# A change to a kernel

A Trainium2 kernel in raw Bass. Each change is traced through the code before it is run; then its result is given, and at the end why.

## The inputs

The reference program's inputs, by name, type and shape:

~~~text
L0_attn_x: float32 [4, 256, 256]
L0_attn_norm1_w: float32 [256]
L0_attn_left_W: float32 [256, 256]
L0_attn_left_b: float32 [256]
L0_attn_right_W: float32 [256, 256]
L0_attn_right_b: float32 [256]
L0_attn_conv_w: float32 [4, 256]
L0_attn_conv_b: float32 [256]
L0_attn_ga_W: float32 [256, 256]
L0_attn_ga_b: float32 [256]
L0_attn_gx_W: float32 [256, 256]
L0_attn_gx_b: float32 [256]
L0_attn_a_param: float32 [256]
L0_attn_out_W: float32 [256, 256]
L0_attn_out_b: float32 [256]
L0_attn_norm2_w: float32 [256]
L0_attn_up1_W: float32 [256, 768]
L0_attn_up1_b: float32 [768]
L0_attn_up2_W: float32 [256, 768]
L0_attn_up2_b: float32 [768]
L0_attn_down_W: float32 [768, 256]
L0_attn_down_b: float32 [256]
L0_ffn_gate_w: float32 [256, 8]
L0_ffn_w1: float32 [8, 256, 1024]
L0_ffn_b1: float32 [8, 1024]
L0_ffn_w2: float32 [8, 1024, 256]
L0_ffn_b2: float32 [8, 256]
L0_c: float32 [4, 256]
L0_wmod: float32 [256, 1536]
~~~

## The kernel

This version passes the check below. Parts that the changes do not touch are left out, as marked.

~~~python
from contextlib import ExitStack
import concourse.bass as bass
from concourse import mybir
ALU = mybir.AluOpType
ACT = mybir.ActivationFunctionType
F32 = mybir.dt.float32
F32R = mybir.dt.float32r
I32 = mybir.dt.int32
BF16 = mybir.dt.bfloat16
P = 128
HT = 512
CAP = 320
class Order:
    def __init__(self):
        self.filled, self.drained, self.at, self.next = [0] * 8, [0] * 8, {}, 0
    def take(self, key, drains=1, bank=None):
        b = self.next if bank is None else bank
        self.next = (b + 1) % 8
        self.filled[b] += 1
        self.at[key] = (b, self.filled[b], self.drained[b])
        self.drained[b] += drains
    def loop(self, key, bank):
        self.at[key] = (bank, self.filled[bank], self.drained[bank])
class Steps:
    def __init__(self, engine, sem):
        self.engine, self.sem, self.n = engine, sem, 0
    def mark(self, ins):
        ins.then_inc(self.sem, 1)
        self.n += 1
        return self.n
    def need(self, n):
        self.engine.wait_ge(self.sem, n)
    def link(self, ins):
        self.need(self.mark(ins))
def adaln_block(nc, I, out):
    B, S, D = I["L0_attn_x"].shape
    H = I["L0_attn_left_W"].shape[1]
    F = I["L0_attn_up1_W"].shape[1]
    _, E = I["L0_ffn_gate_w"].shape
    FE = I["L0_ffn_w1"].shape[2]
    T = B * S
    NH = T // HT
    TT = T // P
    TH = HT // P
    BH = HT // S
    KD, KH, KF, KE = D // P, H // P, F // P, FE // P
    TAPS = I["L0_attn_conv_w"].shape[0]
    PAD = TAPS - 1
# ... lines 49 to 57 left out
    order = Order()
    for key in ["cT", "mod_a", ("xh", 0, 0), ("xh", 0, 1), ("ms", 0), "vec", ("rb", 0), ("xh", 1, 0), ("xh", 1, 1)]:
        order.take(key, drains=2 if key[0] in ("xh", "rb") else 1)
    def take_side(side, hf):
        for m in range(KH):
            order.take((side, hf, m), drains=2 if side == "right" else 1)
# ... lines 64 to 66 left out
    order.take(("rb", 1), drains=2)
# ... lines 68 to 71 left out
    def take_out(hf):
        for dt in range(KD):
            order.take(("out", hf, dt))
# ... lines 75 to 77 left out
    for key in ["mod_b", "gb", "b1"]:
        order.take(key)
    take_gates(1)
# ... lines 81 to 86 stand in the diff
    def take_down(hf):
        for dt in range(KD):
            order.take(("down", hf, dt))
    def take_x2t(hf):
        for p in range(2):
            order.take(("x2t", hf, p), drains=2)
    def take_xh2(hf):
        for dt in range(KD):
            order.take(("xh2", hf, dt), drains=2)
# ... lines 96 to 98 left out
    def take_h2t(hf):
        for p in range(2):
            order.take(("h2t", hf, p))
# ... lines 102 to 107 left out
    order.take(("ms2", 1))
    take_up(0, 3)
    order.take(("rb2", 1), drains=2)
    take_up(0, 4)
    for dt in range(KD):
        order.take(("xr", 1, dt))
    take_up(0, 5)
    take_up(1, 0)
    take_down(0)
# ... lines 117 to 139 stand in the diff
    for j in range(4):
        order.loop(("s1", j), j)
        order.loop(("rest", j), 4 + j)
    ctx = ExitStack()
    with ctx:
        sem = lambda n: ctx.enter_context(nc.semaphore(n))
        bank = [ctx.enter_context(nc.psum_tensor(f"bank{b}", [P, HT], F32)) for b in range(8)]
        filled = [sem(f"bank_filled{b}") for b in range(8)]
        drained = [sem(f"bank_drained{b}") for b in range(8)]
        SA, CA, GA, SB, CB, GB = range(6)
        top = [(nc.sbuf_base + 31) // 32 * 32]
        def at(name, off, shape, dt=F32):
# ... lines 152 to 156 left out
        def new(name, shape, dt=F32):
            n = 4
            for s in shape:
                n *= s
            return at(name, region(n), shape, dt)
        ident = new("ident", [P])
# ... lines 163 to 167 left out
        mod = new("mod", [2 * 5, B])
# ... lines 169 to 172 left out
        gate_w = new("gate_w", [KD, E])
        b2_row = new("b2_row", [D])
        stat = new("stat", [TT, 6])
        mv = new("mv", [TT, 2])
        std = new("std", [TT])
        rstd = new("rstd", [TT])
        rms = new("rms", [2, TH])
        rinv = new("rinv", [2, TH])
        before = new("before", [E, E])
        earlier, all_ones = new("earlier", [P], BF16), new("all_ones", [P], BF16)
        sel_16 = new("sel_16", [TT, E], BF16)
        slot_base = new("slot_base", [E])
        overflow = new("overflow", [1], I32)
        slot_a, slot_b = new("slot_a", [TT], I32), new("slot_b", [TT], I32)
        EXTRA = E + 2
        DX = D + EXTRA
        blank = new("blank", [(CAP + P - 1) // P, EXTRA])
# ... lines 190 to 195 stand in the diff
        o_n = top[0]
        n_hi = new("n_hi", [KD, T], F32R)
        n_lo = new("n_lo", [KD, T], F32R)
# ... lines 199 to 202 left out
        raw_a = new("raw_a", [len(first), KD, D])
# ... lines 204 to 221 left out
        HB = HT * 4
# ... lines 223 to 239 left out
        xhat2 = at("xhat2", o_t + 10 * HB, [TH, D])
# ... lines 241 to 246 left out
        w1_hi, w1_lo, w2_hi, w2_lo = [], [], [], []
# ... lines 248 to 272 left out
        ones = small[:, 0:1]
# ... lines 274 to 276 left out
        def M(which, dt, b):
            return mod[:, 2 * which + dt, b:b + 1]
# ... lines 279 to 284 left out
        vec_in, c_in, ffn_in = sem("vec_in"), sem("c_in"), sem("ffn_in")
# ... lines 286 to 293 left out
        mv_done, std_done, xhat_done = sem("mv_done"), sem("std_done"), sem("xhat_done")
# ... lines 295 to 300 left out
        x2_done = sem("x2_done")
        h2_hi, h2_lo = sem("h2_hi"), sem("h2_lo")
        top_done, exp_done = sem("top_done"), sem("exp_done")
# ... lines 304 to 315 left out
        w1_hi_done, w1_lo_done, w2_hi_done, w2_lo_done = sem("w1_hi_done"), sem("w1_lo_done"), sem("w2_hi_done"), sem("w2_lo_done")
        raw1_in, raw2_in = sem("raw1_in"), sem("raw2_in")
        e1_hi_done, e1_lo_done = sem("e1_hi_done"), sem("e1_lo_done")
        e2_hi_done, e2_lo_done = sem("e2_hi_done"), sem("e2_lo_done")
        eg_hi_done, eg_lo_done = sem("eg_hi_done"), sem("eg_lo_done")
        stored = sem("stored")
# ... lines 322 to 327 stand in the diff
            return ((m[0], n[0]), (m[0], n[1]), (m[1], n[0]))
        x_rows = nc.dram_tensor("x_rows", (E * T, DX), F32, kind="Internal").ap()
        gb_table = nc.dram_tensor("gb_table", (B, D), F32, kind="Internal").ap()
# ... lines 331 to 341 left out
        def _(sp):
# ... lines 343 to 369 left out
            sp.dma_start(by_expert[:, 0:CAP, 0:D],
                         xr[0:CAP].rearrange("(e c) d -> e c d", e=1).to_broadcast([E, CAP, D])).then_inc(rows_filled, 16)
            sp.dma_start(out_rows[T:T + CAP], xr[0:CAP]).then_inc(spare_in, 16)
            sp.wait_ge(blank_done, 2)
            for k in range(ST):
                n = P if k < ST - 1 else LAST
                sp.dma_start(by_expert[:, k * P:k * P + n, D:DX].rearrange("e p d -> p e d"),
                             blank[0:n, k:k + 1, :].to_broadcast([n, E, EXTRA])).then_inc(blank_in, 16)
# ... lines 378 to 380 left out
            sp.dma_start(gb_table, c_row[0:B, :]).then_inc(table_in, 16)
            sp.wait_ge(table_in, 16)
            sp.dma_start(gbb[:].rearrange("p b d -> p (b d)"),
                         gb_table.rearrange("(o b) d -> o (b d)", o=1).to_broadcast([P, B * D])).then_inc(gbb_in, 16)
# ... lines 385 to 438 left out
        def _(pe):
            def begin(key):
                b, _, need = order.at[key]
                if need:
                    pe.wait_ge(drained[b], need)
                return b, bank[b]
            def end(ins, b):
                ins.then_inc(filled[b], 1)
            def until_drained(key, times=1):
                b, _, before_ = order.at[key]
                pe.wait_ge(drained[b], before_ + times)
# ... lines 450 to 492 left out
            pe.wait_ge(xhat_done, 1)
# ... lines 494 to 501 left out
            pe.wait_ge(xhat_done, 2)
# ... lines 503 to 516 left out
            def side(name, n, hf):
                until_drained(("rb", hf), 2)
# ... lines 519 to 521 left out
            def stay_busy(key, w, n):
                b, ps = begin(key)
                for k in range(n):
                    ins = nc.tensor.matmul(ps[:], w[:, 0:P], w[:, 0:HT], start=True, stop=True)
                end(ins, b)
# ... lines 527 to 553 left out
            b, ps = begin("gb")
            for k in range(KD):
                ins = nc.tensor.matmul(ps[0:B, 0:D], cT[:, k, :], wmod_gb[:, k, :], start=(k == 0), stop=(k == KD - 1))
            end(ins, b)
            pe.wait_ge(ffn_in, 16 * 3)
            transposes("b1", lambda j: rows_e[0:E * KE, :], 1, E * KE)
            gates(1)
            pe.wait_ge(a_in[4], 16)
# ... lines 562 to 567 stand in the diff
                pe.wait_ge(n_lo_done, KD * (hf + 1))
                product(("up1", hf, m), wm(0, KD)(m), split_of(n_hi, n_lo, hf), KD)
                product(("up2", hf, m), wm(1, KD)(m), split_of(n_hi, n_lo, hf), KD)
            def down(hf, dts=range(KD)):
                wm_ready(3)
                pe.wait_ge(v_hi_done, KF * (hf + 1))
                pe.wait_ge(v_lo_done, KF * (hf + 1))
                for dt in dts:
                    product(("down", hf, dt), wm(2, KF)(dt), split_of(v_hi, v_lo, hf), KF)
            def to_tokens(key, hf, src):
                for p in range(2):
                    b, ps = begin((key, hf, p))
                    for q in range(2):
                        for dt in range(KD):
# ... lines 582 to 603 stand in the diff
                sel = sel_16
                b, ps = begin(("places", hf))
                t0 = hf * TH
                nc.tensor.matmul(ps[:, 0:TH * E], earlier[:], sel[:, t0:t0 + TH, :].rearrange("p t e -> p (t e)"), start=True, stop=False)
                nc.tensor.matmul(ps[:, TH * E:(TH + 1) * E], all_ones[:], sel[:, t0 + TH - 1, :], start=False, stop=False)
                for t in range(t0 + TH - 1):
                    a = max(t + 1 - t0, 0)
                    n = TH + 1 - a
                    ins = nc.tensor.matmul(ps[:, a * E:(a + n) * E].rearrange("p (t e) -> p t e", e=E), all_ones[:],
# ... lines 613 to 619 stand in the diff
                end(ins, b)
            def second_biases(hf):
                until_drained(("cwT", hf))
                for p in range(2):
                    b, ps = begin(("b2", hf, p))
                    for q in range(2):
                        t = hf * TH + 2 * p + q
                        ins = nc.tensor.matmul(ps[:, q * D:(q + 1) * D], cwT[0:E, t * P:(t + 1) * P], b2_row[0:E, :], start=True, stop=True)
                    end(ins, b)
# ... lines 629 to 637 left out
            x_blocks("xr", 1, x_tok)
            up(0, 5)
            up(1, 0)
# ... lines 641 to 665 stand in the diff
            def all_experts():
                pe.wait_ge(h2_hi, NH * KD)
                pe.wait_ge(h2_lo, NH * KD)
# ... lines 669 to 699 left out
            def first_layer(e):
                s = e % 2
                pe.wait_ge(w1_hi_done, e + 1)
# ... lines 703 to 743 left out
        def _(act):
            def full(key):
                b, n, _ = order.at[key]
                act.wait_ge(filled[b], n)
                return b, bank[b]
            def until_drained(key, times=1):
                b, _, before_ = order.at[key]
                act.wait_ge(drained[b], before_ + times)
# ... lines 752 to 762 left out
            def ln_root(n):
                hf = (n - 1) % NH
                act.wait_ge(mv_done, n)
                nc.scalar.activation(std[:, hf * TH:(hf + 1) * TH], mv[:, hf * TH:(hf + 1) * TH, 1], ACT.Sqrt,
                                     bias=eps_ln).then_inc(std_done, 1)
# ... lines 768 to 782 left out
            act.dma_start(rows_e[0:E * KE, :], I["L0_ffn_b1"].rearrange("e (k p) -> (e k) p", p=P)).then_inc(ffn_in, 16)
            act.dma_start(gate_w[:], packed(I["L0_ffn_gate_w"])).then_inc(ffn_in, 16)
            act.dma_start(b2_row[0:E, :], I["L0_ffn_b2"]).then_inc(ffn_in, 16)
# ... lines 786 to 791 left out
            until_drained("vec")
            act.wait_ge(lru_done, 1)
            def right(hf, m):
                n = hf * KH + m
                b, ps = full(("right", hf, m))
                nc.scalar.activation(rbuf[:, n, :, PAD:], ps[:].rearrange("p (b s) -> p b s", b=BH), ACT.Identity,
                                     bias=C("right_b", m)).then_inc(drained[b], 1)
                nc.scalar.activation(u[:, m, hs[hf]], ps[:], ACT.Identity, bias=lru[:, 7, m:m + 1],
                                     scale=C("conv_w", PAD * KH + m)).then_inc(drained[b], 1)
            def left(hf):
                for m in range(KH):
                    b, ps = full(("left", hf, m))
                    nc.scalar.activation(gel[:, m, hs[hf]], ps[:], ACT.Gelu, bias=C("left_b", m)).then_inc(drained[b], 1)
            def gate_functions(hf, m):
                for g, bias in enumerate(("ga_b", "gx_b")):
                    b, ps = full(("gate", hf, m, g))
                    nc.scalar.activation(tmp[:, 4 * g + hf * KH + m, :], ps[:], ACT.Sigmoid, bias=C(bias, m)).then_inc(drained[b], 1)
            def decays(hf):
                for k in range(hf * KH, (hf + 1) * KH):
                    m = k % KH
                    until_drained(("gate", hf, m, 0))
                    nc.scalar.activation(tmp[:, 8 + k, :], tmp[:, k, :], ACT.Exp, scale=lru[:, 5, m:m + 1]).then_inc(lru_out, 1)
                    act.wait_ge(lru_out, 2 * k + 1)
                    nc.scalar.activation(tmp[:, k, :], tmp[:, k, :], ACT.Tanh, scale=lru[:, 6, m:m + 1]).then_inc(lru_out, 1)
# ... lines 816 to 819 left out
            def keep_x(hf):
                for dt in range(KD):
                    b, ps = full(("xr", hf, dt))
                    nc.scalar.activation(xT[:, dt, hs[hf]], ps[:], ACT.Copy).then_inc(drained[b], 1)
# ... lines 824 to 843 left out
            def v_hi_of(n):
                until_drained(("up2", n // KF, n % KF))
                nc.scalar.activation(v_hi[:, n % KF, hs[n // KF]], v_tile[n % 4], ACT.Copy).then_inc(v_hi_done, 1)
            def up_gelu(n):
                b, ps = full(("up1", n // KF, n % KF))
                if n >= 4:
                    until_drained(("up2", (n - 4) // KF, (n - 4) % KF))
                nc.scalar.activation(g_tile[n % 4], ps[:], ACT.Gelu, bias=C("up1_b", n % KF)).then_inc(drained[b], 1)
                if n >= 1:
                    v_hi_of(n - 1)
            def keep_x2(hf):
                for p in range(2):
                    until_drained(("x2t", hf, p))
                    b, ps = full(("x2t", hf, p))
                    nc.scalar.activation(x2_tok[:, hf * TH + 2 * p:hf * TH + 2 * p + 2, :], ps[:].rearrange("p (q d) -> p q d", q=2),
                                         ACT.Copy).then_inc(drained[b], 1)
            def keep_h2(hf):
# ... lines 861 to 869 stand in the diff
                nc.scalar.activation(cwT[0:E, hs[hf]], ps[0:E, :], ACT.Copy).then_inc(drained[b], 1)
            def keep_biases(hf):
                for p in range(2):
                    b, ps = full(("b2", hf, p))
                    nc.scalar.activation(biases[:, hf * TH + 2 * p:hf * TH + 2 * p + 2, :], ps[:].rearrange("p (q d) -> p q d", q=2),
                                         ACT.Copy).then_inc(drained[b], 1)
            def w1_hi_of(e):
                act.wait_ge(raw1_in, (e + 1) * 16)
                nc.scalar.activation(w1_hi[e % 2][:], e_raw1[:].rearrange("p (k n) -> p k n", k=KD), ACT.Copy).then_inc(w1_hi_done, 1)
# ... lines 879 to 881 left out
            for n in range(NH * KF):
# ... lines 883 to 893 left out
                if n == KF:
                    w1_hi_of(0)
                if n == KF + 3:
                    ln_root(3)
# ... lines 898 to 912 stand in the diff
            def all_experts():
                b, n, _ = order.at[("busy", 2)]
                act.wait_ge(filled[b], n)
                for hf in range(NH):
                    for dt in range(KD):
                        nc.scalar.activation(n_hi[:, dt, hs[hf]], hT[:, dt, hs[hf]], ACT.Copy).then_inc(h2_hi, 1)
                act.wait_ge(rest_done, TT // 2)
                with act.Fori(0, E) as e:
# ... lines 921 to 924 left out
                    for n in range(NH * KE):
# ... lines 926 to 929 left out
                        nc.scalar.activation(g_raw[:, n % 4, :], bank[b][:], ACT.Gelu,
                                             bias=b1_now[:, f:f + 1]).then_inc(drained[b], 1)
# ... lines 932 to 936 left out
            def x_hi(e):
                for dt in range(KD):
                    b, base, _ = order.at[("rest", dt)]
                    act.wait_ge(filled[b], e + base + 1)
                    nc.scalar.activation(xe_hi[e % 2][:, dt, :], bank[b][:, 0:CAP], ACT.Copy).then_inc(xe_hi_done, 1)
            def own_gelu(e, f):
# ... lines 943 to 947 left out
                nc.scalar.activation(own_raw[:, f % 4, :], bank[b][:, 0:CAP], ACT.Gelu, bias=b1c[:, g:g + 1]).then_inc(drained[b], 1)
# ... lines 949 to 970 left out
        def _(dve):
            st = Steps(dve, dve_step)
            def full(key):
                b, n, _ = order.at[key]
                dve.wait_ge(filled[b], n)
                return b, bank[b]
            def until_drained(key, times=1):
                b, _, before_ = order.at[key]
                dve.wait_ge(drained[b], before_ + times)
# ... lines 980 to 986 left out
            dve.sem_inc(g_free, 4)
# ... lines 988 to 1038 left out
            def modulate(key, hf, scale, shift):
                for dt in range(KD):
                    b, ps = full((key, hf, dt))
                    for q in range(BH):
                        bb = hf * BH + q
                        nc.vector.tensor_scalar(hT[:, dt, bb * S:(bb + 1) * S], ps[:, q * S:(q + 1) * S],
                                                M(scale, dt, bb), M(shift, dt, bb), ALU.mult, ALU.add).then_inc(drained[b], 1)
# ... lines 1046 to 1050 left out
            def rms_inverse(key, hf, n):
                until_drained(key)
                nc.vector.reciprocal(rinv[:, hf, :], rms[:, hf, :]).then_inc(rinv_done, 1)
            def rms_apply(key, hf, src, w):
                b, ps = full(key)
                for dt in range(KD):
                    until_drained((src[0], hf, dt), src[1])
                for dt in range(KD):
                    ins = nc.vector.scalar_tensor_tensor(out=xn[:, dt, hs[hf]], in0=hT[:, dt, hs[hf]], scalar=C(w, dt), in1=ps[:],
                                                         op0=ALU.mult, op1=ALU.mult)
                    ins.then_inc(drained[b], 1)
                until_drained(key, 2)
            def rms_lo(key, hf, n):
                b, _, _ = order.at[key]
                for dt in range(KD):
                    dve.wait_ge(n_hi_done, KD * (n - 1) + dt + 1)
                    ins = nc.vector.tensor_tensor(n_lo[:, dt, hs[hf]], xn[:, dt, hs[hf]], n_hi[:, dt, hs[hf]].bitcast(F32), ALU.subtract)
                    ins.then_inc(n_lo_done, 1)
            rms_inverse(("ms", 0), 0, 1)
            ln_apply(x_tiles(1), xhat, 2).then_inc(xhat_done, 1)
            until_drained("vec")
# ... lines 1072 to 1075 left out
            nc.vector.tensor_tensor(lru[:, 7, :], lru[:, 0, :], cols[:, row["conv_b"]:row["conv_b"] + KH], ALU.add).then_inc(lru_done, 1)
            def conv(n):
                hf, m = n // KH, n % KH
                until_drained(("right", hf, m), 2)
                for k in range(PAD):
                    ins = nc.vector.scalar_tensor_tensor(
# ... lines 1082 to 1092 left out
            def m_lo(n):
                dve.wait_ge(wm_hi_done, len(done_m) + 1)
                nc.vector.tensor_tensor(wm_lo[:, n], raw_m[:, n], wm_hi[:, n].bitcast(F32), ALU.subtract).then_inc(wm_lo_done, 1)
# ... lines 1096 to 1107 left out
            def inputs(hf):
                for k in range(hf * KH, (hf + 1) * KH):
                    until_drained(("gate", hf, k % KH, 1))
                    last = st.mark(nc.vector.tensor_tensor(u_of(k), u[:, k % KH, hs[k // KH]], tmp[:, 4 + k, :], ALU.mult))
                return last
            def recur(k):
# ... lines 1114 to 1121 left out
                until_drained(("left", k // KH, k % KH))
                nc.vector.tensor_tensor(y_all[:, k % KH, hs[k // KH]], gel[:, k % KH, hs[k // KH]], u_of(k), ALU.mult).then_inc(y_done, 1)
            def x1_of(hf):
                for dt in range(KD):
                    b, ps = full(("out", hf, dt))
                    nc.vector.scalar_tensor_tensor(out=hT[:, dt, hs[hf]], in0=ps[:], scalar=C("out_b", dt), in1=hT[:, dt, hs[hf]],
                                                   op0=ALU.add, op1=ALU.add).then_inc(drained[b], 1)
            ready = inputs(0)
            conv(2)
            conv(3)
# ... lines 1132 to 1138 stand in the diff
            nc.vector.tensor_copy(b1c[:], ps[:, 0:E * KE]).then_inc(drained[b], 1)
            st.need(ready)
            recur(0)
# ... lines 1142 to 1151 left out
            bounded(c_row[0:B, :], bound_tmp[0:B, 0, :], bound_tmp[0:B, 1, :])
            dve.sem_inc(gb_bounded, 1)
            def v_of(n):
                hf, m = n // KF, n % KF
                until_drained(("up1", hf, m))
                b, ps = full(("up2", hf, m))
                if n >= 4:
# ... lines 1159 to 1166 stand in the diff
                    until_drained(("down", hf, dt))
                    for q in range(BH):
                        bb = hf * BH + q
                        xs = xT[:, dt, bb * S:(bb + 1) * S]
                        ins = nc.vector.scalar_tensor_tensor(out=xs, in0=tmp[:, 2 + dt, q * S:(q + 1) * S], scalar=M(GA, dt, bb), in1=xs,
                                                             op0=ALU.mult, op1=ALU.add)
                        ins.then_inc(x2_done if q else x2_half, 1)
            def x2_tiles(hf):
                tiles = []
                for p in range(2):
                    b, ps = full(("x2t", hf, p))
                    tiles += [(hf * TH + 2 * p + q, ps[:, q * D:(q + 1) * D]) for q in range(2)]
                return tiles
            def second_norm(hf):
                tiles = x2_tiles(hf)
                ln_apply(tiles, xhat2, hf + 3, [order.at[("x2t", hf, p)][0] for p in range(2)], first=hf * TH)
# ... lines 1183 to 1202 stand in the diff
                beats = rank_tmp[:, 0:half].rearrange("p (t e o) -> p t e o", t=TH, e=E)
                ties = rank_tmp[:, half:2 * half].rearrange("p (t e o) -> p t e o", t=TH, e=E)
                st.mark(nc.vector.tensor_tensor(beats, other, mine, ALU.is_gt))
                st.link(nc.vector.tensor_tensor(ties, other, mine, ALU.is_equal))
                dve.wait_ge(ident_done, 3)
                st.link(nc.vector.tensor_tensor(ties, ties, before[:].rearrange("p (t e) o -> p t e o", t=1).to_broadcast([P, TH, E, E]), ALU.mult))
                st.link(nc.vector.tensor_tensor(beats, beats, ties, ALU.add))
                rank = rt[:, 2, ts, :]
                st.link(nc.vector.tensor_reduce(rank, beats, mybir.AxisListType.X, ALU.add))
# ... lines 1212 to 1218 stand in the diff
                nc.vector.tensor_tensor(rt[:, 5, ts, :], rt[:, 3, ts, :], across(big[:, ts]), ALU.mult).then_inc(top_done, 1)
            def slots(hf):
                ts = slice(hf * TH, (hf + 1) * TH)
                b, ps = full(("places", hf))
                if hf == NH - 1:
                    most = small[:, 32:33]
                    st.link(nc.vector.tensor_reduce(most, ps[:, TH * E:(TH + 1) * E], mybir.AxisListType.X, ALU.max))
                    nc.vector.tensor_scalar(overflow[:], most, float(CAP), None, ALU.is_gt).then_inc(overflow_done, 1)
                slot, sel = rt[:, 7, ts, :], rt[:, 6, ts, :]
                st.need(slot_base_ready)
                nc.vector.tensor_tensor(slot, ps[:, 0:TH * E].rearrange("p (t e) -> p t e", e=E),
                                        slot_base[:].rearrange("p (t e) -> p t e", t=1).to_broadcast([P, TH, E]), ALU.add).then_inc(drained[b], 1)
                until_drained(("places", hf))
                st.link(nc.vector.tensor_tensor(slot, slot, sel, ALU.mult))
                st.mark(nc.vector.tensor_reduce(high[:, ts], slot, mybir.AxisListType.X, ALU.max))
                st.link(nc.vector.tensor_reduce(both[:, ts], slot, mybir.AxisListType.X, ALU.add))
                nc.vector.scalar_tensor_tensor(out=slot_a[:, ts], in0=both[:, ts], scalar=-1.0, in1=high[:, ts], op0=ALU.add, op1=ALU.subtract).then_inc(slots_done, 1)
                nc.vector.tensor_scalar(slot_b[:, ts], high[:, ts], -1.0, None, ALU.add).then_inc(slots_done, 1)
            def w1_lo_of(e):
                dve.wait_ge(w1_hi_done, e + 1)
                nc.vector.tensor_tensor(w1_lo[e % 2][:], e_raw1[:].rearrange("p (k n) -> p k n", k=KD), w1_hi[e % 2][:].bitcast(F32),
                                        ALU.subtract).then_inc(w1_lo_done, 1)
            def w2_lo_of(e):
                dve.wait_ge(w2_hi_done, e + 1)
                nc.vector.tensor_tensor(w2_lo[e % 2][:], e_raw2[:].rearrange("p (k n) -> p k n", k=KE), w2_hi[e % 2][:].bitcast(F32),
# ... lines 1244 to 1249 stand in the diff
                    rms_inverse(("ms2", 1), 1, 4)
                if n == 3:
                    rms_apply(("rb2", 1), 1, ("out", 1), "norm2_w")
                    m_lo(2)
                if n == 4:
                    rms_lo(("rb2", 1), 1, 2)
            until_drained(("xr", 0, 0))
# ... lines 1257 to 1282 stand in the diff
                    until_drained(("b2", hf, k))
                    until_drained(("h2t", hf, k))
                    until_drained(("x2t", hf, 1), 2)
                    if p == 0:
                        dve.wait_ge(gbb_in, 16)
                    g = gbb[:, 2 * p * P // S:2 * p * P // S + 1, :].to_broadcast([P, 2, D])
                    bits = biases[:, 2 * p:2 * p + 2, :]
                    st.link(nc.vector.tensor_tensor(bits, bits, h2_rows[:, 2 * p:2 * p + 2, 0:D], ALU.add))
                    st.link(nc.vector.tensor_tensor(bits, bits, g, ALU.mult))
                    nc.vector.tensor_tensor(x2_tok[:, 2 * p:2 * p + 2, :], x2_tok[:, 2 * p:2 * p + 2, :], bits, ALU.add).then_inc(rest_done, 1)
# ... lines 1293 to 1295 left out
            with dve.If(ov == 0):
                def x_lo(e):
                    for dt in range(KD):
                        b, base, _ = order.at[("rest", dt)]
                        dve.wait_ge(xe_hi_done, e * KD + dt + 1)
                        nc.vector.tensor_tensor(xe_lo[e % 2][:, dt, :], bank[b][:, 0:CAP], xe_hi[e % 2][:, dt, :].bitcast(F32), ALU.subtract).then_inc(xe_lo_done, 1)
                def own_lo_of(e, f):
                    dve.wait_ge(own_hi_done, e * KE + f + 1)
                    nc.vector.tensor_tensor(own_lo[e % 2][:, f, :], own_raw[:, f % 4, :], own_hi[e % 2][:, f, :].bitcast(F32), ALU.subtract).then_inc(own_lo_done, 1)
                def keep_y(e, k):
# ... lines 1306 to 1313 left out
                    nc.vector.scalar_tensor_tensor(out=y_tok[e % 2][0:n, k, :], in0=bank[b][0:n, 0:D], scalar=meta[0:n, e, k, e:e + 1],
                                                   in1=gb_rows[e % 2][0:n, k, :], op0=ALU.mult, op1=ALU.mult).then_inc(drained[b], 1)
# ... lines 1316 to 1332 left out
            with dve.Else():
                st.n = at_branch
                nc.vector.memset(acc[:], 0.0).then_inc(acc_turn, 1)
                for hf in range(NH):
                    for dt in range(KD):
                        dve.wait_ge(h2_hi, hf * KD + dt + 1)
                        nc.vector.tensor_tensor(n_lo[:, dt, hs[hf]], hT[:, dt, hs[hf]], n_hi[:, dt, hs[hf]].bitcast(F32), ALU.subtract).then_inc(h2_lo, 1)
                with dve.Fori(0, E) as e:
                    for n in range(NH * KE):
                        hf, f = n // KE, n % KE
                        dve.wait_ge(eg_hi_done, e * NH * KE + n + 1)
                        nc.vector.tensor_tensor(g_lo[:, f, hs[hf]], g_raw[:, n % 4, :], g_hi[:, f, hs[hf]].bitcast(F32), ALU.subtract).then_inc(eg_lo_done, 1)
                        dve.wait_ge(eg_lo_done, e * NH * KE + n + 1)
                        dve.sem_inc(g_free, 1)
                    for t8 in range(TT):
# ... lines 1348 to 1350 left out
                        nc.vector.scalar_tensor_tensor(out=acc[:, t8, :], in0=bank[b][:, 0:D], scalar=rt[:, 5, t8, bass.ds(e, 1)],
                                                       in1=acc[:, t8, :], op0=ALU.mult, op1=ALU.add).then_inc(drained[b], 1)
                        dve.wait_ge(drained[b], e * (TT // 4) + before_ + t8 // 4 + 1)
                        dve.sem_inc(acc_turn, 1)
                for t in range(TT):
                    st.link(nc.vector.tensor_tensor(acc[:, t, :], acc[:, t, :], gbb[:, t * P // S, :], ALU.mult))
                    nc.vector.tensor_tensor(acc[:, t, :], acc[:, t, :], x2_tok[:, t, :], ALU.add).then_inc(acc_done, 1)
        @block.gpsimd
        def _(pool):
            hs = [slice(h * HT, (h + 1) * HT) for h in range(NH)]
            load_vectors(pool, names[1::2], vec2_in)
            nc.gpsimd.memset(ident[:], 0.0).then_inc(ident_done, 1)
# ... lines 1363 to 1377 left out
            def until_drained(key, times=1):
                b, _, before_ = order.at[key]
                pool.wait_ge(drained[b], before_ + times)
            def lo(dst, whole, hi, done):
                nc.gpsimd.tensor_tensor(dst, whole, hi.bitcast(F32), ALU.subtract).then_inc(done, 1)
# ... lines 1383 to 1385 left out
            nc.gpsimd.iota(marks[:, :, D + E + 1:DX], [[1, TT // (S // P)], [0, S // P]], base=0, channel_multiplier=0).then_inc(marks_done, 1)
            for n in range(NH * KF):
                hf, m = n // KF, n % KF
                pool.wait_ge(v_hi_done, n + 1)
                lo(v_lo[:, m, hs[hf]], v_tile[n % 4], v_hi[:, m, hs[hf]], v_lo_done)
            def scatter(t, slots_, done):
                nc.gpsimd.indirect_dma_start(x_rows, bass.IndirectOffsetOnAxis(ap=slots_[:, t:t + 1], axis=0), h2_rows[:, t, :], None).then_inc(done, 16)
# ... lines 1393 to 1399 stand in the diff
                pool.wait_ge(slots_done, 2 * hf + 2)
                for j in range(TH):
# ... lines 1402 to 1410 left out
            with pool.If(ov == 0):
# ... lines 1412 to 1422 left out
                def add_y(e):
                    if e >= 1:
                        pool.wait_ge(y_added[(e - 1) % 2], 16 * ST * ((e - 1) // 2 + 1))
                    for k, n in spans:
                        b, _, before_ = order.at[("rest", 2 + k % 2)]
                        pool.wait_ge(drained[b], before_ + e * (1 if k % 2 else 2) + k // 2 + 1)
                        nc.gpsimd.indirect_dma_start(out_rows, bass.IndirectOffsetOnAxis(ap=ids[0:n, e, k, E:E + 1], axis=0),
                                                     y_tok[e % 2][0:n, k, :], None, compute_op=ALU.add).then_inc(y_added[e % 2], 16)
# ... lines 1431 to 1460 left out
~~~

## The check

Each version is built for the chip and then run in the instruction-level simulator with its race detector on. The run must end, and the outputs must be finite and agree with the reference within bounds. A version can fail by a data race, a semaphore race, a deadlock, NaN or inf, wrong values, a read of memory that it has not written, or a refusal by the build. The simulator fills memory that was never written with NaN and refuses most reads of bytes that still belong to an earlier tile.

## Change 1, to the kernel above

~~~diff
--- before.py
+++ after.py
@@ -81,6 +81,7 @@
     take_out(0)
     order.take(("ms2", 0))
     order.take(("rb2", 0), drains=2)
+    order.take("gate_sums")
     def take_up(hf, m):
         order.take(("up1", hf, m))
         order.take(("up2", hf, m))
@@ -117,23 +118,22 @@
     take_up(1, 1)
     take_up(1, 2)
     take_x2t(0)
+    order.take(("logits", 0))
     take_up(1, 3)
     take_up(1, 4)
     take_up(1, 5)
     take_xh2(0)
     order.take(("down", 1, 0))
-    order.take(("logits", 0), drains=2)
     take_h2t(0)
+    order.take(("places", 0))
     order.take(("down", 1, 1))
-    order.take(("places", 0))
+    take_x2t(1)
+    order.take(("logits", 1))
     order.take(("cwT", 0))
-    take_x2t(1)
     take_biases(0)
-    order.take(("busy", 1), drains=0)
     take_xh2(1)
-    order.take(("logits", 1), drains=2)
+    order.take(("places", 1))
     take_h2t(1)
-    order.take(("places", 1))
     order.take(("cwT", 1))
     take_biases(1)
     order.take(("busy", 2), drains=0)
@@ -190,6 +190,9 @@
         lru = new("lru", [8, KH])
         a_col = new("a_col", [KH])
         rt = new("rt", [9, TT, E])
+        gate_by_batch, shift_by_batch = [rt[:, n].rearrange("p t e -> p (t e)").rearrange("p (k b e) -> p k b e", k=KD, b=B) for n in (4, 8)]
+        gate_sums = new("gate_sums", [2, B, E])
+        centred = new("centred", [TH])
         o_xT = top[0]
         xT = new("xT", [KD, T])
         hT = new("hT", [KD, T])
@@ -322,6 +325,7 @@
         dve_step, pool_step = sem("dve_step"), sem("pool_step")
         acc_done = sem("acc_done")
         g_free, acc_turn = sem("g_free"), sem("acc_turn")
+        gates_scaled, centred_done = sem("gates_scaled"), sem("centred_done")
         bias_done, gb_bounded, gbb_in = sem("bias_done"), sem("gb_bounded"), sem("gbb_in")
         abs_done, x2_half = sem("abs_done"), sem("x2_half")
         def three(m, n):
@@ -562,6 +566,13 @@
             out_products(0)
             mean_square2(0)
             spread2(0)
+            pe.wait_ge(gates_scaled, 2)
+            b, ps = begin("gate_sums")
+            for g, w in enumerate((gate_by_batch, shift_by_batch)):
+                for dt in range(KD):
+                    ins = nc.tensor.matmul(ps[:, g * B * E:(g + 1) * B * E], ones.to_broadcast([P, P]), w[:, dt].rearrange("p b e -> p (b e)"),
+                                           start=(g == 0 and dt == 0), stop=(g == 1 and dt == KD - 1))
+            end(ins, b)
             wm_ready(2)
             def up(hf, m):
                 pe.wait_ge(n_hi_done, KD * (hf + 1))
@@ -582,22 +593,30 @@
                             t = hf * TH + 2 * p + q
                             ins = nc.tensor.transpose(ps[:, q * D + dt * P:q * D + (dt + 1) * P], src[:, dt, t * P:(t + 1) * P], ident[:])
                     end(ins, b)
-            def x2_to_tokens(hf):
-                pe.wait_ge(x2_done, KD * (hf + 1))
-                to_tokens("x2t", hf, xT)
+            def x2_and_logits(hf, dt):
+                pe.wait_ge(x2_done, KD * hf + dt + 1)
+                for p in range(2):
+                    b, ps = begin(("x2t", hf, p)) if dt == 0 else (order.at[("x2t", hf, p)][0], bank[order.at[("x2t", hf, p)][0]])
+                    for q in range(2):
+                        t = hf * TH + 2 * p + q
+                        ins = nc.tensor.transpose(ps[:, q * D + dt * P:q * D + (dt + 1) * P], xT[:, dt, t * P:(t + 1) * P], ident[:])
+                    if dt == KD - 1:
+                        end(ins, b)
+                b, ps = begin(("logits", hf)) if dt == 0 else (order.at[("logits", hf)][0], bank[order.at[("logits", hf)][0]])
+                for j in range(TH):
+                    t = hf * TH + j
+                    ins = nc.tensor.matmul(ps[:, j * E:(j + 1) * E], xT[:, dt, t * P:(t + 1) * P], gate_by_batch[:, dt, t * P // S, :],
+                                           start=(dt == 0 and j == 0), stop=(dt == KD - 1 and j == TH - 1))
+                if dt == KD - 1:
+                    end(ins, b)
             def xhat2_blocks(hf):
                 pe.wait_ge(xhat_done, hf + 3)
                 for dt in range(KD):
                     transposes(("xh2", hf, dt), lambda j: xhat2[:, j, dt * P:(dt + 1) * P], TH, P)
-            def logits(hf):
-                b, ps = begin(("logits", hf))
+            def h2_to_tokens(hf):
                 for dt in range(KD):
                     until_drained(("xh2", hf, dt), 2)
-                    for j in range(TH):
-                        t = hf * TH + j
-                        ins = nc.tensor.matmul(ps[:, j * E:(j + 1) * E], hT[:, dt, t * P:(t + 1) * P], gate_w[:, dt, :],
-                                               start=(dt == 0 and j == 0), stop=(dt == KD - 1 and j == TH - 1))
-                end(ins, b)
+                to_tokens("h2t", hf, hT)
             def places(hf):
                 pe.wait_ge(consts2_done, 3)
                 pe.wait_ge(sel_done, hf + 1)
@@ -613,7 +632,7 @@
                                            sel[:, t:t + 1, :].to_broadcast([P, n, E]), start=False, stop=(t == t0 + TH - 2))
                 end(ins, b)
             def turn_weights(hf):
-                pe.wait_ge(top_done, 2 * hf + 2)
+                pe.wait_ge(top_done, 3 * hf + 3)
                 b, ps = begin(("cwT", hf))
                 for j in range(TH):
                     ins = nc.tensor.transpose(ps[0:E, j * P:(j + 1) * P], rt[:, 5, hf * TH + j, :], ident[:])
@@ -641,25 +660,23 @@
             down(0)
             up(1, 1)
             up(1, 2)
-            x2_to_tokens(0)
+            for dt in range(KD):
+                x2_and_logits(0, dt)
             up(1, 3)
             up(1, 4)
             up(1, 5)
             xhat2_blocks(0)
             down(1, [0])
-            logits(0)
-            to_tokens("h2t", 0, hT)
+            h2_to_tokens(0)
+            places(0)
             down(1, [1])
-            places(0)
+            x2_and_logits(1, 0)
             turn_weights(0)
-            x2_to_tokens(1)
+            x2_and_logits(1, 1)
             second_biases(0)
-            pe.wait_ge(w1_hi_done, 1)
-            stay_busy(("busy", 1), w1_hi[0].rearrange("p k n -> p (k n)"), 6)
             xhat2_blocks(1)
-            logits(1)
-            to_tokens("h2t", 1, hT)
             places(1)
+            h2_to_tokens(1)
             turn_weights(1)
             second_biases(1)
             stay_busy(("busy", 2), w1_hi[0].rearrange("p k n -> p (k n)"), 16)
@@ -861,9 +878,27 @@
                 for p in range(2):
                     b, ps = full(("h2t", hf, p))
                     nc.scalar.activation(h2_rows[:, hf * TH + 2 * p:hf * TH + 2 * p + 2, 0:D], ps[:].rearrange("p (q d) -> p q d", q=2), ACT.Copy).then_inc(drained[b], 1)
+            def modulate2(hf):
+                for dt in range(KD):
+                    b, ps = full(("xh2", hf, dt))
+                    for q in range(BH):
+                        bb = hf * BH + q
+                        nc.scalar.activation(hT[:, dt, bb * S:(bb + 1) * S], ps[:, q * S:(q + 1) * S], ACT.Identity,
+                                             scale=M(CB, dt, bb), bias=M(SB, dt, bb)).then_inc(drained[b], 1)
+            def norm2(hf):
+                act.wait_ge(centred_done, 1)
+                for j in range(TH):
+                    b, ps = full(("x2t", hf, j // 2))
+                    ins = nc.scalar.activation(xhat2[:, j, :], ps[:, j % 2 * D:(j % 2 + 1) * D], ACT.Identity,
+                                               scale=rstd[:, hf * TH + j:hf * TH + j + 1], bias=centred[:, j:j + 1])
+                    if j % 2:
+                        ins.then_inc(drained[b], 1)
+                for p in range(2):
+                    until_drained(("x2t", hf, p))
+                act.sem_inc(xhat_done, 1)
             def numerators(hf):
                 ts = slice(hf * TH, (hf + 1) * TH)
-                until_drained(("logits", hf), 2)
+                act.wait_ge(top_done, 3 * hf + 1)
                 nc.scalar.activation(rt[:, 1, ts, :], rt[:, 0, ts, :], ACT.Exp).then_inc(exp_done, 1)
             def keep_weights(hf):
                 b, ps = full(("cwT", hf))
@@ -898,15 +933,18 @@
                 if n == KF + 4:
                     keep_x2(0)
             v_hi_of(NH * KF - 1)
-            numerators(0)
+            modulate2(0)
             keep_h2(0)
             w2_hi_of(0)
+            numerators(0)
+            ln_root(4)
             keep_weights(0)
-            ln_root(4)
+            norm2(1)
+            modulate2(1)
+            keep_h2(1)
             keep_biases(0)
             keep_x2(1)
             numerators(1)
-            keep_h2(1)
             keep_weights(1)
             keep_biases(1)
             w1_hi_of(1)
@@ -1132,7 +1170,12 @@
             b, ps = full("mod_b")
             nc.vector.tensor_copy(mod[:, 2 * GA:2 * GB, :], ps[:, 2 * GA * B:2 * GB * B].rearrange("p (j b) -> p j b", b=B)).then_inc(drained[b], 1)
             until_drained("mod_b")
-            st.mark(nc.vector.tensor_scalar(mod[:, 2 * CB:2 * CB + 2, :], mod[:, 2 * CB:2 * CB + 2, :], 1.0, None, ALU.add))
+            st.link(nc.vector.tensor_scalar(mod[:, 2 * CB:2 * CB + 2, :], mod[:, 2 * CB:2 * CB + 2, :], 1.0, None, ALU.add))
+            dve.wait_ge(ffn_in, 16 * 3)
+            gates_now = gate_w[:].rearrange("p k (o e) -> p k o e", o=1).to_broadcast([P, KD, B, E])
+            for w, which in ((gate_by_batch, CB), (shift_by_batch, SB)):
+                by_batch = mod[:, 2 * which:2 * which + 2, :].rearrange("p k (b o) -> p k b o", o=1).to_broadcast([P, KD, B, E])
+                nc.vector.tensor_tensor(w, gates_now, by_batch, ALU.mult).then_inc(gates_scaled, 1)
             b, ps = full("gb")
             nc.vector.tensor_copy(c_row[0:B, :], ps[0:B, 0:D]).then_inc(drained[b], 1)
             b, ps = full("b1")
@@ -1159,8 +1202,8 @@
                     dve.wait_ge(v_lo_done, n - 3)
                 nc.vector.scalar_tensor_tensor(out=v_tile[n % 4], in0=ps[:], scalar=C("up2_b", m), in1=g_tile[n % 4],
                                                op0=ALU.add, op1=ALU.mult).then_inc(drained[b], 1)
-            def x2_of(hf):
-                for dt in range(KD):
+            def x2_of(hf, dts=range(KD)):
+                for dt in dts:
                     b, ps = full(("down", hf, dt))
                     nc.vector.scalar_tensor_tensor(out=tmp[:, 2 + dt, :], in0=ps[:], scalar=C("down_b", dt), in1=hT[:, dt, hs[hf]],
                                                    op0=ALU.add, op1=ALU.add).then_inc(drained[b], 1)
@@ -1183,20 +1226,34 @@
                 until_drained(("x2t", hf, 0))
                 until_drained(("x2t", hf, 1))
                 dve.sem_inc(xhat_done, 1)
-            def centre(hf):
+            def token_logits(hf):
                 ts = slice(hf * TH, (hf + 1) * TH)
+                bs = slice(hf * BH, (hf + 1) * BH)
+                def per_token(v):
+                    return v.rearrange("p (b q e) -> p b q e", b=BH, e=1).to_broadcast([P, BH, TH // BH, E])
+                def per_batch(g):
+                    return gate_sums[:, g, bs, :].rearrange("p b (q e) -> p b q e", q=1).to_broadcast([P, BH, TH // BH, E])
+                lg = rt[:, 0, ts, :].rearrange("p (b q) e -> p b q e", b=BH)
                 b, ps = full(("logits", hf))
-                lg = ps[:, 0:TH * E].rearrange("p (t e) -> p t e", e=E)
-                nc.vector.tensor_reduce(big[:, ts], lg, mybir.AxisListType.X, ALU.max).then_inc(drained[b], 1)
+                st.link(nc.vector.tensor_tensor(lg, per_token(mv[:, ts, 0]), per_batch(0), ALU.mult))
+                nc.vector.tensor_tensor(lg, ps[:, 0:TH * E].rearrange("p (b q e) -> p b q e", b=BH, e=E), lg, ALU.subtract).then_inc(drained[b], 1)
                 until_drained(("logits", hf))
-                nc.vector.tensor_tensor(rt[:, 0, ts, :], lg, across(big[:, ts]), ALU.subtract).then_inc(drained[b], 1)
+                if hf:
+                    inverse(hf)
+                    nc.vector.scalar_tensor_tensor(out=centred[:], in0=mv[:, ts, 0], scalar=-1.0, in1=rstd[:, ts],
+                                                   op0=ALU.mult, op1=ALU.mult).then_inc(centred_done, 1)
+                st.link(nc.vector.tensor_tensor(lg, lg, per_token(rstd[:, ts]), ALU.mult))
+                st.link(nc.vector.tensor_tensor(lg, lg, per_batch(1), ALU.add))
+            def inverse(hf):
+                ts = slice(hf * TH, (hf + 1) * TH)
+                dve.wait_ge(std_done, hf + 3)
+                st.link(nc.vector.reciprocal(rstd[:, ts], std[:, ts]))
             big, high, both = small[:, 24:24 + TT], small[:, 40:40 + TT], small[:, 48:48 + TT]
             def across(v):
                 return v.rearrange("p (t e) -> p t e", e=1).to_broadcast([P, TH, E])
             def choose(hf):
                 ts = slice(hf * TH, (hf + 1) * TH)
-                dve.wait_ge(exp_done, hf + 1)
-                pe_ = rt[:, 1, ts, :]
+                pe_ = rt[:, 0, ts, :]
                 mine = pe_.rearrange("p t (e o) -> p t e o", o=1).to_broadcast([P, TH, E, E])
                 other = pe_.rearrange("p t (o e) -> p t o e", o=1).to_broadcast([P, TH, E, E])
                 half = TH * E * E
@@ -1212,7 +1269,14 @@
                 sel = rt[:, 6, ts, :]
                 nc.vector.tensor_scalar(sel_16[:, ts, :], rank, 2.0, None, ALU.is_lt).then_inc(sel_done, 1)
                 st.link(nc.vector.tensor_scalar(sel, rank, 2.0, None, ALU.is_lt))
-                st.link(nc.vector.tensor_tensor(rt[:, 3, ts, :], sel, pe_, ALU.mult))
+            def centre(hf):
+                ts = slice(hf * TH, (hf + 1) * TH)
+                st.link(nc.vector.tensor_reduce(big[:, ts], rt[:, 0, ts, :], mybir.AxisListType.X, ALU.max))
+                nc.vector.tensor_tensor(rt[:, 0, ts, :], rt[:, 0, ts, :], across(big[:, ts]), ALU.subtract).then_inc(top_done, 1)
+            def weights(hf):
+                ts = slice(hf * TH, (hf + 1) * TH)
+                dve.wait_ge(exp_done, hf + 1)
+                st.link(nc.vector.tensor_tensor(rt[:, 3, ts, :], rt[:, 6, ts, :], rt[:, 1, ts, :], ALU.mult))
                 st.link(nc.vector.tensor_reduce(big[:, ts], rt[:, 3, ts, :], mybir.AxisListType.X, ALU.add))
                 st.link(nc.vector.reciprocal(big[:, ts], big[:, ts]))
                 nc.vector.tensor_tensor(h2_rows[:, ts, D:D + E], rt[:, 3, ts, :], across(big[:, ts]), ALU.mult).then_inc(top_done, 1)
@@ -1244,6 +1308,9 @@
                                         ALU.subtract).then_inc(w2_lo_done, 1)
             for n in range(KF + 1):
                 v_of(n)
+                if n == 0:
+                    b, ps = full("gate_sums")
+                    nc.vector.tensor_copy(gate_sums[:], ps[:, 0:2 * B * E].rearrange("p (g b e) -> p g b e", g=2, b=B)).then_inc(drained[b], 1)
                 if n == 1:
                     x1_of(1)
                 if n == 2:
@@ -1257,26 +1324,30 @@
             until_drained(("xr", 0, 1))
             x2_of(0)
             v_of(KF + 1)
+            until_drained("gate_sums")
             w1_lo_of(0)
             v_of(KF + 2)
             ln_stats(x2_tiles(0))
             v_of(KF + 3)
             second_norm(0)
+            token_logits(0)
             v_of(KF + 4)
             v_of(KF + 5)
-            modulate("xh2", 0, CB, SB)
+            until_drained(("up2", 1, KF - 1))
+            choose(0)
             centre(0)
-            choose(0)
-            slots(0)
             until_drained(("xr", 1, 0))
             until_drained(("xr", 1, 1))
-            x2_of(1)
+            x2_of(1, [0])
+            slots(0)
+            weights(0)
+            x2_of(1, [1])
             ln_stats(x2_tiles(1))
-            second_norm(1)
-            modulate("xh2", 1, CB, SB)
+            token_logits(1)
+            choose(1)
             centre(1)
-            choose(1)
             slots(1)
+            weights(1)
             for hf in range(NH):
                 for k in range(2):
                     p = 2 * hf + k
@@ -1393,7 +1464,7 @@
             def to_experts(hf):
                 for p in range(2):
                     until_drained(("h2t", hf, p))
-                pool.wait_ge(top_done, 2 * hf + 1)
+                pool.wait_ge(top_done, 3 * hf + 2)
                 pool.wait_ge(slots_done, 2 * hf + 1)
                 for j in range(TH):
                     scatter(hf * TH + j, slot_a, a_scattered[hf])
~~~

### Trace

1. Hunks in order.
- Bank order: "gate_sums" is added; ("logits", hf) moves and drains once; places, x2t(1), logits(1) and cwT are reordered; ("busy", 1) is removed.
- SBUF: views of rt planes 4 and 8, gate_sums, centred. Semaphores: gates_scaled, centred_done.
- PE: gate sums; x2_and_logits per dt; h2_to_tokens; turn_weights waits for 3 per half; the tail order is new.
- ACT: modulate2, norm2, a new numerators wait, a new tail order.
- DVE: scaled gates, split x2_of, token_logits, inverse, choose/centre/weights, a new tail order.
- Pool: the top_done count.

2. Shapes. The rearrange of rt[:, n] needs TT = KD*B. The two D-wide halves of a 512-column bank give D = 256, KD = 2. BH = 2 (the `x2_done if q else x2_half` pair) gives S = 256; with NH = 2, T = 1024, B = 4, TT = 8 = 2*4. The printed code uses planes 0, 1, 2, 3, 5, 6, 7 of rt, so 4 and 8 are free there. `t * P // S` gives batches 0, 0, 1, 1 for half 0 and 2, 2, 3, 3 for half 1, matching `gate_sums[:, g, bs, :]`. Growth is small.

3. Algebra. h2 = (x - mean)*rstd*C + shift. The logit is rstd*(x·Cg - mean*sum(Cg)) + sum(shift*g). token_logits forms mean*sum0, subtracts it from PSUM, multiplies by rstd and adds sum1, so the values agree. choose now ranks raw logits, the same order as centred exponentials up to rounding.

4. gate_sums accumulation. Only g = 0, dt = 0 carries start. g = 1 uses disjoint columns whose bits that start cleared, so its dt = 0 overwrites and dt = 1 adds. This is the first idiom in the Trainium skill's PSUM page. The +1 on CB is linked before both products; `pe.wait_ge(gates_scaled, 2)` orders the PE reads. DVE copies the bank at n == 0 and `until_drained("gate_sums")` precedes its use.

5. logits accumulation. dt = 0, j = 0 starts; j = 1..3 overwrite cleared columns; dt = 1 adds. The interleaved x2t transposes and cwT use other banks, so their flags do not reach it. x2_done thresholds are 1, 2, 3, 4, one increment per dt.

6. top_done. centre(0) makes 1, weights(0) 2 and 3, centre(1) 4, weights(1) 5 and 6. numerators waits for 1 and 4, Pool for 2 and 5, turn_weights for 3 and 6. All match. The rewrite of big in weights follows exp_done, which follows centre.

7. Is mv visible to token_logits(1)? `ln_stats(x2_tiles(1))` is followed by `per_token(mv[:, ts, 0])`, with only a wait on the logits bank between. The std_done wait comes later, in inverse. The Trainium skill's Vector page says same-engine order does not make a read after a write safe. Whether ln_stats waits on its own last write is in left-out lines, so this stays a possible race. For half 0, second_norm stands between; its waits are also partly unprinted.

8. Bank predecessors. Number the takes from up(1,1): up(1,1) 0,1; up(1,2) 2,3; x2t(0) 4,5; logits(0) 6; up(1,3) 7,8; up(1,4) 9,10; up(1,5) 11,12; xh2(0) 13,14; down(1,0) 15; h2t(0) 16,17; places(0) 18; down(1,1) 19; x2t(1) 20,21; logits(1) 22; cwT(0) 23; b2(0) 24,25; xh2(1) 26,27; places(1) 28; h2t(1) 29,30; cwT(1) 31. take_biases is not printed; second_biases and keep_biases use two keys, p = 0 and 1, so it is taken as two default takes. Each take waits for the one eight before it.

9. First trips. xh2(0) 13 waits for x2t(0,1) at 5: DVE's ln_apply drains it once and keep_x2(0), at n == KF + 4, the second time. 14 waits for logits(0) at 6, drained by token_logits(0) before v_of(KF + 4). Both arrive.

10. Middle trips. x2t(1,1) 21 waits for xh2(0,0), drained by modulate2(0). logits(1) 22 waits for xh2(0,1), likewise. cwT(0) 23 waits for down(1,0), drained by x2_of(1,[0]). b2(0) waits for h2t(0), drained by keep_h2(0). xh2(1) 26 waits for places(0), drained by slots(0); 27 waits for down(1,1), drained by x2_of(1,[1]). All can proceed.

11. places(1), 28, has x2t(1,0), 20, before it on its bank. `take_x2t` gives drains=2, and begin waits for `need`, which includes both. Who supplies them? norm2(1) gives one, on `if j % 2`. The other is keep_x2(1), `ACT.Copy).then_inc(drained[b], 1)`. Could ln_stats add one? For half 0, ln_apply receives the banks and gives the first, keep_x2 the second, and the total is 2, so ln_stats gives none.

12. ACT order after the change: keep_weights(0), norm2(1), modulate2(1), keep_h2(1), keep_biases(0), keep_x2(1). keep_h2(1) opens with `full(("h2t", hf, p))`, a wait until PE has filled h2t(1,0). PE order: second_biases(0), xhat2_blocks(1), places(1), h2_to_tokens(1). So PE stands in begin(("places", 1)) until keep_x2(1) drains; keep_x2(1) stands behind keep_h2(1); keep_h2(1) needs h2_to_tokens(1), which stands behind places(1) on PE. That is a closed cycle.

13. Can another increment break it? drained counts on that bank come only from its users: earlier ones are already counted in `need`, and the next user is places(1) itself, drained by slots(1), which waits for its fill. The old order had PE place logits(1) and h2t(1) before places(1), with ACT issuing keep_x2(1) before keep_h2(1). The new order turns h2t(1) and places(1) around on PE, and keep_x2(1) and keep_h2(1) on ACT. No schedule escapes, since both queues issue their waits in program order.

14. Remaining places. norm2(1) rewrites xhat2 after modulate2(0) has waited for the xh2(0) fills, so the transposes have read it. rstd and centred reach ACT through centred_done. norm2's reads of the x2t banks follow DVE's ln_stats through the same semaphore. choose(0) no longer waits for exp_done, and the added wait on up2(1, KF - 1) covers g_tile's last reader; where rank_tmp lies is left out.

15. Weighing. The cycle of PE places(1), ACT keep_h2(1) and ACT keep_x2(1) is met on every schedule, given two default takes for b2. The mv read of step 7 would come earlier, but depends on unseen lines. Forecast: the run should stop with PE waiting on drained for places(1) and ACT waiting on filled for h2t(1).

Verdict before the run: it deadlocks (chance of passing: 7 in 100).

### Result

The version failed with a data race.

~~~text
RaceCondition: Single-core race (core 0)
READ(mv_63) without proper synchronization with prior op WRITE(mv_63) which is DVE instruction #216, but this READ is only synchronized with DVE instructions through #215.
Prior Instruction I-3739 : DVE BNStatsAggregate wait:S[dve_step]>=91 out=[dt.float32@mv_63_set+8:[[16, 128], [1, 2]]] in=[dt.float32@stat_62_set+24:[[48, 128], [1, 6]]] 
Current Instruction I-3744 : DVE TensorTensor wait:S[bank_filled1]>=11 out=[dt.float32@rt_79_set+32:[[576, 128], [1, 32]]] in=[dt.float32@mv_63_set+8:[[16, 128], [2, 4], [0, 8]], dt.float32@gate_sums_80_set+16:[[64, 128], [8, 2], [0, 2], [1, 8]]] op=AluOpType.mult  update:S[dve_step]++1
~~~

## Trying a fix

Step 7 found it: DVE #216, tile 4's BNStatsAggregate I-3739, writes `mv`; I-3744 reads it, ordered only through #215. Waiting for `mv_done`, already guarding `ln_root`, covers all four tiles. Steps 11 and 12 also hold: with this bank order and PE order, `keep_x2(1)` must precede `keep_h2(1)`.

~~~diff
--- before.py
+++ after.py
@@ -942,7 +942,7 @@
             norm2(1)
             modulate2(1)
+            keep_x2(1)
             keep_h2(1)
             keep_biases(0)
-            keep_x2(1)
             numerators(1)
             keep_weights(1)
@@ -1235,4 +1235,5 @@
                     return gate_sums[:, g, bs, :].rearrange("p b (q e) -> p b q e", q=1).to_broadcast([P, BH, TH // BH, E])
                 lg = rt[:, 0, ts, :].rearrange("p (b q) e -> p b q e", b=BH)
+                dve.wait_ge(mv_done, hf + 3)
                 b, ps = full(("logits", hf))
                 st.link(nc.vector.tensor_tensor(lg, per_token(mv[:, ts, 0]), per_batch(0), ALU.mult))
~~~

`mv_done` reaches 4 from the same statistics that release `ln_root(4)`, so the new wait ends and orders every aggregate before the read. `keep_x2(1)` needs only `norm2(1)`'s drains, so it releases `places(1)` and `h2t(1)` before ACT waits for `h2t(1)`. No count or space changes. The remaining risk is a race later in the new tail, including `rank_tmp`, whose placement is left out; passing is likelier. Chance of passing: 80 in 100.

The patched version passed the check.

The run confirms the two moves together: the race is gone and the tail ends. It tests neither hunk alone, and the patched version was not run on a chip. Waiting for `mv_done` cures the race; moving `keep_x2(1)` breaks the cycle. The lines that raise `mv_done` are left out, so that its count covers all four tiles is inferred from `ln_root` and from the passing run. ACT now issues `keep_h2(1)` and `keep_biases(0)` behind `keep_x2(1)`. In half 0 the new wait likely adds no order, since `second_norm(0)` stands between. No other printed place needs mending.

## Why change 1 failed

The deciding rule is in the Trainium skill's Vector page: program order on DVE does not make a same-engine read after write safe. `full(("logits", hf))` is a count that PE raises, and it says nothing about DVE's aggregates.

In the passing kernel `second_norm(1)` followed `ln_stats`, and std is formed on ACT behind `act.wait_ge(mv_done, n)`.

The second fault has its own rule: each queue issues its waits in program order, so an instruction that supplies a drain must not stand behind a wait that needs that drain.

The page adds that one intervening DVE op removes the staleness it measured. Tile 4 may therefore come out right on a chip, while the last aggregate, likely directly ahead of the multiply, is the one exposed. The failing version was not run there.

The trace in hindsight. Step 7 reached the pair, "a possible race", but step 15 ranked it below the deadlock. Two things were printed. `token_logits` has no wait on `mv_done` or on `st` before its read. The code's completion signal for `mv` is `mv_done`, which only `ln_root` is shown waiting for, with `std_done` carrying the order back to DVE. The change moved the `mv` read ahead of that return path.

This made the race likely, and a race there comes first: `places(1)` waits for `sel_done`, raised by `choose(1)`, after `token_logits(1)`. Step 12 has PE standing in `begin(("places", 1))`; it must pass that `sel_done` wait first.

The cycle itself holds on recount, given two default takes for b2: steps 11 and 12 stand. No run showed it, because the race stopped the first run and the patched version has `keep_x2(1)` ahead of `keep_h2(1)`.

To carry over. When a change moves a DVE read of a DVE-written statistic ahead of the round trip through another engine that used to order it, look for a completion wait between that write and the new read. A wait on a PE-filled bank does not serve unless PE's fill was itself ordered after that write.
